# A change to a kernel

A Trainium2 kernel in raw Bass. Each change is traced through the code before it is run; then its result is given, and at the end why.

## The inputs

From the reference program:

~~~python
kernel_name = 'mk_flamingo_gated_d1_seqx_r4_0a0707'
~~~

The reference program's inputs, by name, type and shape:

~~~text
x: float32 [4, 1024, 256]
ctx_768: float32 [4, 154, 192]
mask_BxS2_bk0: bool [4, 154]
g_xattn: float32 [1]
g_ffn: float32 [1]
L0_xattn_W_q: float32 [256, 512]
L0_xattn_W_k: float32 [192, 512]
L0_xattn_W_v: float32 [192, 512]
L0_xattn_W_o: float32 [512, 256]
L0_xattn_b_o: float32 [256]
L0_ffn_gate_w: float32 [32, 256]
L0_ffn_e_bias: float32 [32]
L0_ffn_up_w: float32 [32, 128, 256]
L0_ffn_down_w: float32 [32, 256, 128]
L0_ffn_shared_up_w: float32 [512, 256]
L0_ffn_shared_down_w: float32 [256, 512]
~~~

## The kernel

This version passes the check below. Parts that the changes do not touch are left out, as marked.

~~~python
from contextlib import ExitStack
import concourse.bass as bass
from concourse import mybir
F32 = mybir.dt.float32
BF16 = mybir.dt.bfloat16
I32 = mybir.dt.int32
U32 = mybir.dt.uint32
U8 = mybir.dt.uint8
ALU = mybir.AluOpType
ACT = mybir.ActivationFunctionType
AX_X = mybir.AxisListType.X
P = 128
EPS = 1e-5
BIG = 3.0e38
MASKED = 2.0 ** 100
RSQRT_MAGIC = 1597463007.0
ROUTED_SCALE = 2.5
N_TOK, D = 4096, 256
NB, J = 4, 154
NH, DH, INNER = 8, 64, 512
KC, MC = D // P, INNER // P
NE, NG, GE, TOPG, TOPK = 32, 8, 4, 4, 6
NT = N_TOK // P
TB = 4
NBLK = NT // TB
JP = 160
NCH = NH * JP // P
N_WIN = 8
BANK_H = (3, 2, 3)
BANK_0 = (0, 3, 5)
HALVES = ((0, 4), (1, 5), (2, 6), (3, 7))
REGION = N_TOK + P
N_TILES = 224
N_PAIRS = N_TILES // 2
DUMMY = NE * REGION
WIN = P + J + P
V_SIZE = N_WIN * P
V_AT = NT * D
K_AT = V_AT + NB * V_SIZE
PROB_AT = K_AT + MC * NB * J
Q_AT = PROB_AT + NCH * P
ATT_AT = Q_AT + MC * P
TAIL = NE * 512
RING_BANKS = (0, 1, 2, 3, 4, 5, 7)
FIRST_Q = 11
HEAD_ORDER = ((0, 0), (1, 1), (0, 1), (1, 2), (2, 2), (3, 3), (2, 3), (3, 4), (4, 5), (5, 6), (4, 6), (5, 7), (6, 7),
              (7, 8), (6, 8), (7, 9))
C_EYE, C_IOTA, C_BASE, C_TRI, C_CUM, C_TILE, C_EXP, C_SEG, C_PAD, C_DST = 0, 128, 160, 192, 320, 448, 672, 673, 674, 675
C_UP = C_DST + TB * TOPK
PAUSE = 320
R_ID, R_W, R_TO, R_BASE, ROW = D, D + TOPK, D + 2 * TOPK, D + 3 * TOPK, D + 3 * TOPK + 2
GAP, FULL = 5, 3
DVE_NORM = tuple(t for t in range(10, NT) if t % 4 in (2, 3))
ACT_NORM = tuple(t for t in range(10, NT) if t % 4 in (0, 1))
ROW_0 = DUMMY - TOPK * N_TOK
EARLY, EARLY_PAIRS, XT_EARLY = 8, 8, 6
SEG_END = (EARLY, EARLY, 12, 16, 20, 24, 28, 30, 31, NT)
NSEG = len(SEG_END)
NTAB = -(-NSEG // 4)
C_ALL = C_UP + 4 * NTAB
TABLES = [(4 * a, min(4, NSEG - 4 * a) * NE) for a in range(NTAB)]
DONE = [-(-((TOPK * P * t + NE * (P - 1)) // P) // 2) for t in SEG_END[:-1]]
assert (TOPK * P * EARLY - NE * (P - 1)) // P >= 2 * EARLY_PAIRS
PART_READY = {0: DONE[1], 8: DONE[2], 12: DONE[3], 16: DONE[4], 20: DONE[5], 24: DONE[6]}
PART_LOAD = {DONE[1] + 5 + 12 * t // 5: t for t in range(24)}
PART_LOAD.update({DONE[6] + 5 + 2 * i: 24 + i for i in range(4)})
STORED = sum(p + 13 < N_PAIRS for p in PART_LOAD)
N_EARLY, N_LAST = len(PART_LOAD), NT - SEG_END[6]
ROWS_T, UP, DOWN = 1, 3, 5
LATE = [(i, s) for i in range(FULL, NBLK) for s in range(8) if i >= GAP or s >= 4][:-TB]
SHARED_STEP = {1 + 27 * k // 7: task for k, task in enumerate(LATE)}
def flamingo_block(nc, x, x_t, ctx_t, mask, g_xattn, g_ffn, w_q, w_k, w_v, w_o, b_o, gate_t, e_bias,
                   w_sh, w_moe, consts, out):
    x_tiles = x.rearrange("(t p) d -> p t d", p=P)
    out_tiles = out.rearrange("(t p) d -> t p d", p=P)
    rows = nc.dram_tensor("routed_rows", [DUMMY + NE * P + P, ROW], F32, kind="Internal").ap()
    parts = nc.dram_tensor("token_parts", [TOPK * N_TOK + N_TILES * P, D], F32, kind="Internal").ap()
    part_tiles = parts[0:TOPK * N_TOK, :].rearrange("(t p k) d -> t p (k d)", p=P, k=TOPK)
    with ExitStack() as ctx:
        def sb(name, shape, dt):
            return ctx.enter_context(nc.sbuf_tensor(name, shape, dt))
        def sem(name):
            return ctx.enter_context(nc.semaphore(name))
        ps = ctx.enter_context(nc.psum_tensor("ps", [P, 8, 512], F32))
        x_all = sb("x_all", [P, NT, D], F32)
        big = sb("big", [P, TAIL + 4 * TB * P + TB * ROW + 432], F32)
        xt_in = big[:, 0:V_AT].rearrange("p (t c n) -> p t c n", t=NT, c=KC)
        v_all = [big[:, V_AT + b * V_SIZE:V_AT + (b + 1) * V_SIZE] for b in range(NB)]
# ... lines 89 to 92 left out
        up_sh = w_shared[:, 0:1024].rearrange("p (c s n) -> p c s n", c=KC, s=4)
        down_sh = w_shared[:, 1024:2048].rearrange("p (s n) -> p s n", s=4)
        gate_w = sb("gate_w", [P, KC, NE], F32)
        cst = sb("cst", [P, C_ALL], F32)
# ... lines 97 to 102 left out
        gates = sb("gates", [P, 2], F32)
        tanh_g = sb("tanh_g", [P, 2], F32)
        tri_bf = sb("tri_bf", [P, P], BF16)
        ones_bf = sb("ones_bf", [P, P], BF16)
        pad_row = sb("pad_row", [P, ROW], F32)
        st1 = sb("st1", [P, 4, 6], F32)
        mv1 = sb("mv1", [P, NT, 2], F32)
        rstd1 = sb("rstd1", [P, NT], F32)
        nwt = sb("nwt", [P, 3, NT], F32)
        st2 = sb("st2", [P, 6], F32)
        mask_bf = sb("mask_bf", [P, NB, J], BF16)
        mv2 = sb("mv2", [P, 2 * TB, 2], F32)
        rstd2 = sb("rstd2", [P, TB], F32)
# ... lines 116 to 118 left out
        q_t = [big[:, Q_AT:ATT_AT].rearrange("p (m n) -> p m n", m=MC),
               x_n1[:, :, :].rearrange("p a d -> p (a d)").rearrange("p (m n) -> p m n", m=MC)]
        x_n2 = sb("x_n2", [P, 8, ROW], F32)
        mid = sb("mid", [P, 12 * ROW + 2 * 1024], F32)
        ring = mid[:, 0:12 * ROW].rearrange("p (r j d) -> p r j d", r=6, j=2)
# ... lines 124 to 167 left out
        mask_u8 = picked[:, :, :, :].rearrange("p t k e -> p (t k e)")[:, 0:NB * J // 4].bitcast(U8)
        sel = sb("sel", [P, TB, NE], BF16)
        run = sb("run", [P, (NSEG + 1) * NE], BF16)
# ... lines 171 to 216 left out
        s_mask = sem("mask_row_ready")
# ... lines 218 to 240 left out
        s_x2t = sem("normed_2_t")
        s_up = sem("shared_hidden_psum")
        s_relu = sem("shared_relu")
        s_h = sem("shared_hidden")
        s_dn = sem("shared_out_psum")
        s_acc = sem("shared_added")
        s_dn2 = sem("late_shared_out_psum")
        s_acc2 = sem("late_shared_added")
        s_lg = sem("logits_psum")
        s_le = sem("logits_exp")
# ... lines 251 to 263 left out
        s_zf = sem("padding_cleared")
# ... lines 265 to 267 left out
        s_ewu = sem("expert_up_weights_copied")
        s_eht = sem("expert_hidden_t")
        s_ey = [sem(f"expert_out_by_{e}") for e in ("act", "dve")]
        s_pick = sem("row_weights_ready")
        s_ys = [sem(f"expert_out_scattered_{i}") for i in range(8)]
        s_pl = [sem(f"parts_loaded_{i}") for i in range(3)]
        s_pl2 = [sem(f"late_parts_loaded_{i}") for i in range(N_LAST)]
        s_pp = sem("parts_psum")
        s_pause = sem("scatter_paused")
        s_fin = sem("tile_finished")
        s_st = sem("output_stored")
        norm_sets = [x_n2[:, 0:TB, :], x_n2[:, TB:2 * TB, :], x_n2b, x_n2c]
        def normed_blk(b):
            return norm_sets[b % 3 if b < NBLK - 1 else 3]
        def normed(t):
            return normed_blk(t // TB)[:, t % TB, :]
        def x2t_bank(b, j):
            return 5 if j == 0 else 6 if b < NBLK - 1 else 4
        def xt(p):
            return xt_early[p % 2] if p < XT_EARLY else xt_late[:, p % 2, :]
        block = ctx.enter_context(nc.Block())
        def map_groups():
            for b in range(0, NB, 2):
                for m in range(MC):
                    yield "k", b // 2, m
                for i in range(2):
                    for n in range(2):
                        yield "v", b + i, n
        groups = list(map_groups())
        def saved(eng, g):
            return (g + 2) // 2 if eng == 0 else (g + 1) // 2
        @block.sync
        def _(sp):
            def load_x(i):
                sp.dma_start(x_all[:, 8 * i:8 * i + 8, :], x_tiles[:, 8 * i:8 * i + 8, :]).then_inc(s_x[i], 16)
            def load_x_t(i):
                sp.dma_start(xt_in[:, 8 * i:8 * i + 8, :, :], x_t[:, 8 * i:8 * i + 8, :, :]).then_inc(s_xt[i], 16)
            sp.dma_start(wk, w_k).then_inc(s_wk, 16)
            sp.dma_start(wv, w_v).then_inc(s_wv, 16)
            load_x(0)
            sp.dma_start(wq, w_q).then_inc(s_wq, 16)
            load_x_t(0)
            sp.dma_start(wo, w_o).then_inc(s_wo, 16)
            for i in range(1, 4):
                load_x(i)
                load_x_t(i)
            sp.wait_ge(s_ready, 1)
            sp.dma_start(rows[DUMMY:DUMMY + NE * P, :].rearrange("(t p) d -> p t d", p=P),
                         pad_row[:].unsqueeze(1).broadcast_to([P, NE, ROW])).then_inc(s_zf, 16)
            sp.dma_start(w_shared[:], w_sh).then_inc(s_sh, 16)
            for i in range(2):
                sp.wait_ge(s_hq, NT // 2 * (i + 1))
                sp.dma_start(w_exp[:, 8 * i:8 * i + 8, :], w_moe[:, 8 * i:8 * i + 8, :]).then_inc(s_we[i], 16)
            sp.wait_ge(s_av, NT)
            sp.dma_start(w_exp[:, 16:NE, :], w_moe[:, 16:NE, :]).then_inc(s_we[2], 16)
            sp.wait_ge(s_end, 1)
            regs = [[sp.alloc_register(f"sp_row_{i}_{j}") for j in range(4)] for i in range(4)]
            for q in range(NE // 4):
                sp.load(regs[q % 4], end_i[0:1, 4 * q:4 * q + 4])
                for j in range(4):
                    at = sp.snap(regs[q % 4][j], min_val=0, max_val=DUMMY)
                    sp.dma_start(rows[bass.ds(at, P), :], pad_row[:]).then_inc(s_zf, 16)
            for i in range(EARLY // TB):
                sp.wait_ge(s_sca[i], 16 * 24)
            sp.wait_ge(s_row, 1)
            sp.wait_ge(s_up, 4 * 5)
            def load_rows(p):
                if p % 2 == 0:
                    sp.load(regs[p // 2 % 4], row_i[0:1, 2 * p:2 * p + 4])
                if p >= 6:
                    sp.wait_ge(s_step, ROWS_T + p - 6)
                    sp.wait_ge(s_pick, (p - 6) // 2 + 1)
                for j in range(2):
                    at = sp.snap(regs[p // 2 % 4][p % 2 * 2 + j], min_val=0, max_val=DUMMY + NE * P)
                    sp.dma_start(ring[:, p % 6, j, :], rows[bass.ds(at, P), :]).then_inc(s_ld[p % 6], 16)
            def store(t):
                sp.wait_ge(s_fin, t + 1)
                sp.dma_start(out_tiles[t], x_all[:, t, :]).then_inc(s_st, 16)
            for p in range(N_PAIRS):
                if p == EARLY_PAIRS:
                    for i in range(3):
                        sp.wait_ge(s_sca[i], 16 * 24 * len(range(i, NBLK, 3)))
                    sp.wait_ge(s_zf, 16 * (NE + 1))
                load_rows(p)
                if p - 13 in PART_LOAD:
                    store(PART_LOAD[p - 13])
            sp.wait_ge(s_step, DOWN + N_PAIRS - 1)
            for i in range(N_LAST):
                t = NT - N_LAST + i
                if t in SEG_END:
                    done = DONE[SEG_END.index(t) + 1] if t < SEG_END[-2] else N_PAIRS
                    for j in range(8):
                        sp.wait_ge(s_ys[j], 32 * -(-(done - j) // 8))
                sp.dma_start(sums[:, i, :, :].rearrange("p k d -> p (k d)"), part_tiles[NT - N_LAST + i]).then_inc(s_pl2[i], 16)
            for t in range(STORED, NT - N_LAST):
                store(t)
            sp.wait_ge(s_st, 16 * NT)
        @block.gpsimd
        def _(pool):
# ... lines 367 to 372 left out
            for r in range(3):
                nc.gpsimd.memset(norm_sets[r][:, :, R_BASE:ROW], 0.0)
            nc.gpsimd.memset(run[:], 0.0)
            nc.gpsimd.memset(group_2[:, :, NG:12], -BIG)
# ... lines 377 to 380 left out
            def add_bias(t):
                pool.wait_ge(s_var, t // 2 + 1)
                nc.gpsimd.tensor_tensor(x_all[:, t, :], x_all[:, t, :], bias_o[:], ALU.add).then_inc(s_xb, 1)
            for t in range(8):
                add_bias(t)
            def normalise(T):
                pool.wait_ge(s_rs, T + 1)
                p3 = prob[T % 3].rearrange("p (h j) -> p h j", h=NH)[:, :, 0:J]
                nc.gpsimd.tensor_tensor(p3, p3, rsum[:, T % 2, :].unsqueeze(2).broadcast_to([P, NH, J]),
                                        ALU.mult).then_inc(s_pn, 1)
            paused = [0]
            def pause():
                if paused[0]:
                    pool.wait_ge(s_pause, paused[0])
                else:
                    pool.wait_ge(s_xb, NT)
                paused[0] += 1
                nc.gpsimd.memset(bias_o[:].bitcast(BF16)[:, 0:PAUSE], 0.0).then_inc(s_pause, 1)
            def scatter(i):
                t, k = i // TOPK, i % TOPK
                if t % TB == 0 and k == 0:
                    pool.wait_ge(s_slot, t // TB + 1)
                nc.gpsimd.indirect_dma_start(
                    rows, bass.IndirectOffsetOnAxis(ap=slots[:, t, k:k + 1], axis=0), normed(t), None
                ).then_inc(s_sca[t // TB % 3], 16)
# ... lines 406 to 432 left out
            for p in range(N_PAIRS):
                pool.wait_ge(s_ey[p % 2], p // 2 + 1)
                pool.wait_ge(s_step, min(DOWN + p + 2, N_PAIRS + 4))
                for j in range(2):
                    nc.gpsimd.indirect_dma_start(
                        parts, bass.IndirectOffsetOnAxis(ap=place[:, p // 2 % 8, p % 2 * 2 + j:p % 2 * 2 + j + 1], axis=0),
                        y_sb[p % 8][:, j * D:(j + 1) * D], None,
                        bounds_check=bound, oob_is_err=False).then_inc(s_ys[p % 8], 16)
        @block.scalar
        def _(act):
            A = nc.scalar
# ... lines 444 to 452 left out
            act.dma_start(gate_w[:], gate_t).then_inc(s_const, 16)
            act.dma_start(mask_u8, mask.rearrange("b j -> (b j)").partition_broadcast(P)).then_inc(s_mrow, 16)
            act.wait_ge(s_const, 16 * 6)
            A.activation(tanh_g[:], gates[:], ACT.Tanh).then_inc(s_tanh, 1)
            act.drain()
            def save_q(T):
                act.wait_ge(s_hq, T + 1)
                A.activation(q_t[T % 2].rearrange("p m n -> p (m n)"), ps[:, 6, :], ACT.Copy).then_inc(s_q, 1)
            for g, (kind, b, n) in enumerate(groups):
# ... lines 462 to 467 left out
                if g == 8:
                    act.wait_ge(s_wo, 16)
                    A.activation(wo, wo, ACT.Copy, scale=tanh_g[:, 0:1]).then_inc(s_wos, 1)
                if kind == "k":
                    A.activation(k_all[:, n, 2 * b * J:2 * (b + 1) * J], ps[:, bank, 0:2 * J], ACT.Copy,
                                 scale=DH ** -0.5).then_inc(s_ma, 1)
                else:
                    A.activation(v_all[b][:, 512 * n:512 * n + 512], ps[:, bank, :], ACT.Copy).then_inc(s_ma, 1)
            def exps(T, q):
                if q < 2:
                    act.wait_ge(s_max, 2 * T + q + 1)
                if q == 0 and T >= 3:
                    act.wait_ge(s_ptp, 2 * T - 4)
                for i in range(BANK_H[q]):
                    h = BANK_0[q] + i
                    ins = A.activation(prob[T % 3][:, h * JP:h * JP + J], ps[:, q, i * J:(i + 1) * J], ACT.Exp,
                                       bias=nmax[:, T % 2, h:h + 1], scale=rstd1[:, T:T + 1], accum_out=esum[:, T % 2, h:h + 1])
                ins.then_inc(s_exp, 1)
            def normalise(T):
                act.wait_ge(s_rs, T + 1)
                for h in range(NH):
                    p1 = prob[T % 3][:, h * JP:h * JP + J]
                    ins = A.activation(p1, p1, ACT.Copy, scale=rsum[:, T % 2, h:h + 1])
                ins.then_inc(s_pna, 1)
            def save_prob_t(T, g):
                if g <= 1:
                    act.wait_ge(s_ptp, 2 * T + g + 1)
                if g == 0 and T >= 1:
                    act.wait_ge(s_hq, T + 4)
                n = 256 if g == 2 else 512
                A.activation(prob_t[:, 512 * g:512 * g + n], ps[:, 3 + g % 2, 0:n], ACT.Copy).then_inc(s_pt, 1)
            def save_heads(T):
                act.wait_ge(s_hq, T + 5)
                A.activation(att_t, ps[:, 7, :], ACT.Copy).then_inc(s_at, 1)
            def hidden(i, s):
                act.wait_ge(s_up, 4 * i + s + 1)
                if s == 0 and i >= 2:
                    act.wait_ge(s_dn, 2 * (i - 1))
                h = h_shared[i][:, s, :]
                A.activation(h, ps[:, s, :], ACT.Relu).then_inc(s_relu, 1)
                act.drain()
                A.activation(h, h, ACT.Square).then_inc(s_h, 1)
            def hidden_late(i, s):
                act.wait_ge(s_up, 4 * i + s + 1)
                if s == 0:
                    act.wait_ge(s_dn2, 4 * (i - FULL))
                h = h_late[:, s, :]
                A.activation(h, ps[:, 4, :], ACT.Relu).then_inc(s_relu, 1)
                act.drain()
                A.activation(h, h, ACT.Square).then_inc(s_h, 1)
            def save_x2t(b, j):
                act.wait_ge(s_x2p, b + 1)
                if b == NBLK - 1:
                    act.wait_ge(s_av, NT)
                A.activation(x2t[b][:, :, 256 * j:256 * j + 256].rearrange("p c (t n) -> p c t n", t=2),
                             ps[:, x2t_bank(b, j), :].rearrange("p (t c n) -> p c t n", t=2, c=KC), ACT.Copy).then_inc(s_x2t, 1)
            def logits_exp(b):
                act.wait_ge(s_lg, b + 1)
                if b >= 1:
                    act.wait_ge(s_lt, b)
                A.activation(exp_t[:], ps[:, 5, 0:P], ACT.Exp, scale=-1.0).then_inc(s_le, 1)
# ... lines 529 to 565 left out
            def save_rows_t(p):
                act.wait_ge(s_step, ROWS_T + p)
                if p == XT_EARLY:
                    act.wait_ge(s_sca[1], 16 * 24 * 3)
                A.activation(xt(p), ps[:, p % 2, :], ACT.Copy).then_inc(s_xts, 1)
            regs = [[act.alloc_register(f"act_exp_{i}_{j}") for j in range(4)] for i in range(2)]
            def copy_up(p):
                if p == 0:
                    act.wait_ge(s_row, 1)
                    for i in range(3):
                        act.wait_ge(s_we[i], 16)
                if p % 2 == 0:
                    act.load(regs[p // 2 % 2], exp_i[0:1, 2 * p:2 * p + 4])
                for j in range(2):
                    e = act.snap(regs[p // 2 % 2][p % 2 * 2 + j], min_val=0, max_val=NE - 1)
                    ins = A.activation(w_up[p % 2][:, j, :], w_exp[:, bass.ds(e, 1), 0:256].rearrange("p a n -> p (a n)"), ACT.Copy)
                ins.then_inc(s_ewu, 1)
            def save_out(p):
                act.wait_ge(s_step, DOWN + p)
                act.wait_ge(s_pick, p // 2 + 1)
                if p == 6:
                    act.wait_ge(s_sca[1], 16 * 24 * 2)
                if p >= 8:
                    act.wait_ge(s_ys[p % 8], 32 * (p // 8))
                for j in range(2):
                    ins = A.activation(y_sb[p % 8][:, j * D:(j + 1) * D], ps[:, 6, j * D:(j + 1) * D], ACT.Copy,
                                       scale=pair_w[:, p // 2 % 8, j, 0:1])
                ins.then_inc(s_ey[0], 1)
            def load_parts(t):
                if t in PART_READY:
                    for i in range(8):
                        act.wait_ge(s_ys[i], 32 * -(-(PART_READY[t] - i) // 8))
                if t == 0:
                    act.wait_ge(s_dn2, 4)
                if t >= 3:
                    act.wait_ge(s_fin, t - 2)
                act.dma_start(parts_sb[t % 3].rearrange("p k d -> p (k d)"), part_tiles[t]).then_inc(s_pl[t % 3], 16)
            for p in range(2):
                save_rows_t(p)
                copy_up(p)
            for p in range(N_PAIRS + 2):
                if p + 2 < N_PAIRS:
                    save_rows_t(p + 2)
                    copy_up(p + 2)
                if p >= 2 and p % 2 == 0:
                    save_out(p - 2)
                if p in SHARED_STEP and SHARED_STEP[p][1] < 4:
                    hidden_late(*SHARED_STEP[p])
                if p in PART_LOAD:
                    load_parts(PART_LOAD[p])
            for t in range(NT - N_LAST, NT):
                act.wait_ge(s_fin, t + 1)
                act.dma_start(out_tiles[t], x_all[:, t, :]).then_inc(s_st, 16)
        @block.vector
        def _(dve):
            V = nc.vector
            def newton(var, y, a, half, tmp):
                V.tensor_scalar(a, var, EPS, None, ALU.add)
                V.tensor_scalar(half, var, EPS, -0.5, ALU.add, ALU.mult)
                dve.drain()
                V.tensor_scalar(tmp.bitcast(I32), a.bitcast(I32), 1, None, ALU.logical_shift_right)
                dve.drain()
                V.tensor_scalar(y.bitcast(I32), tmp.bitcast(I32), -1.0, RSQRT_MAGIC, ALU.mult, ALU.add)
                dve.drain()
                for _ in range(3):
                    V.tensor_tensor(a, y, y, ALU.mult)
                    dve.drain()
                    V.tensor_tensor(a, a, half, ALU.mult)
                    dve.drain()
                    V.scalar_tensor_tensor(y, a, 1.5, y, ALU.add, ALU.mult)
                    dve.drain()
            dve.wait_ge(s_const, 16 * 6)
            dve.wait_ge(s_tanh, 1)
            dve.wait_ge(s_mrow, 16)
            V.tensor_scalar(mask_bf[:].rearrange("p b j -> p (b j)"), mask_u8, -1.0, MASKED / DH, ALU.add, ALU.mult).then_inc(s_mask, 1)
            V.tensor_copy(tri_bf[:], cst[:, C_TRI:C_TRI + P])
            V.tensor_scalar(bias_o[:], bias_o[:], tanh_g[:, 0:1], None, ALU.mult)
            dve.wait_ge(s_clr, 1)
            V.memset(pad_row[:, R_BASE:R_BASE + 1], 1.0).then_inc(s_ready, 1)
            def stats(t):
                dve.wait_ge(s_x[t // 8], 16)
                for i in range(2):
                    ins = V.bn_stats(st1[:, t % 4 + i, :], x_all[:, t + i, :])
                ins.then_inc(s_var, 1)
                dve.drain()
                for i in range(2):
                    V.bn_aggr(mv1[:, t + i, :], st1[:, t % 4 + i, :])
            def norm_in_scale(a, b):
                dve.drain()
                n = slice(a, b)
                newton(mv1[:, n, 1], rstd1[:, n], nwt[:, 0, n], nwt[:, 1, n], nwt[:, 2, n])
            for g, (kind, b, n) in enumerate(groups):
                if g % 2 == 0:
# ... lines 659 to 661 left out
                if kind == "k":
                    V.tensor_scalar(k_all[:, n, 2 * b * J:2 * (b + 1) * J], ps[:, bank, 0:2 * J], DH ** -0.5, None,
                                    ALU.mult).then_inc(s_mv, 1)
                else:
                    V.tensor_copy(v_all[b][:, 512 * n:512 * n + 512], ps[:, bank, :]).then_inc(s_mv, 1)
                if g == 3:
# ... lines 668 to 678 left out
            def maxima(T, q):
                if q == 0:
                    dve.wait_ge(s_sc, T + 1)
                h, n = BANK_0[q], BANK_H[q]
                V.tensor_reduce(nmax[:, T % 2, h:h + n], ps[:, q, 0:n * J].rearrange("p (a j) -> p a j", a=n),
                                op=ALU.max, axis=AX_X, negate=True)
            def scale_maxima(T, a, b):
                dve.drain()
                V.tensor_scalar(nmax[:, T % 2, a:b], nmax[:, T % 2, a:b], rstd1[:, T:T + 1], None, ALU.mult).then_inc(s_max, 1)
            def invert(T):
                dve.wait_ge(s_exp, 3 * T + 3)
                V.reciprocal(rsum[:, T % 2, :], esum[:, T % 2, :]).then_inc(s_rs, 1)
            def normalise(T):
                p3 = prob[T % 3].rearrange("p (h j) -> p h j", h=NH)[:, :, 0:J]
                V.tensor_tensor(p3, p3, rsum[:, T % 2, :].unsqueeze(2).broadcast_to([P, NH, J]), ALU.mult).then_inc(s_pnv, 1)
            def residual_add(T):
                dve.wait_ge(s_av, T + 1)
                dve.wait_ge(s_xb, T + 1)
                V.tensor_tensor(x_all[:, T, :], ps[:, 7, 0:D], x_all[:, T, :], ALU.add).then_inc(s_x1, 1)
            def residual_stats(T):
                dve.drain()
                V.bn_stats(st2[:], x_all[:, T, :])
                dve.drain()
                V.bn_aggr(mv2[:, T % (2 * TB), :], st2[:])
            def norm_out(b):
# ... lines 704 to 727 left out
                if b >= 1:
                    V.tensor_scalar(total[:], total[:], tanh_g[:, 1:2], ROUTED_SCALE, ALU.mult, ALU.mult)
                dve.drain()
                V.scalar_tensor_tensor(y, a, 1.5, y, ALU.add, ALU.mult)
                if b >= 1:
                    V.tensor_tensor(r[:, :, R_W:R_W + TOPK], w, total[:].unsqueeze(2).broadcast_to([P, TB, TOPK]),
                                    ALU.mult).then_inc(s_slot, 1)
                dve.drain()
                for _ in range(2):
                    V.tensor_tensor(a, y, y, ALU.mult)
                    dve.drain()
                    V.tensor_tensor(a, a, half, ALU.mult)
                    dve.drain()
                    V.scalar_tensor_tensor(y, a, 1.5, y, ALU.add, ALU.mult)
                    dve.drain()
                if 3 <= b < NBLK - 1:
                    dve.wait_ge(s_x2p, b - 2)
                    dve.wait_ge(s_sca[b % 3], 16 * 24 * (b // 3))
                for i in range(TB):
                    T = TB * b + i
                    V.tensor_scalar(normed(T)[:, 0:D], x_all[:, T, :], mv[:, i, 0:1], rstd2[:, i:i + 1],
                                    ALU.subtract, ALU.mult).then_inc(s_xn2, 1)
            def add_shared(i, h):
                dve.wait_ge(s_dn, 2 * i + h + 1)
                x2 = x_all[:, TB * i + 2 * h:TB * i + 2 * h + 2, :].rearrange("p t d -> p (t d)")
                V.scalar_tensor_tensor(x2, ps[:, 6 + h, :], tanh_g[:, 1:2], x2, ALU.mult, ALU.add).then_inc(s_acc, 1)
            def add_late(t):
                dve.wait_ge(s_dn2, t - TB * FULL + 1)
                V.scalar_tensor_tensor(x_all[:, t, :], ps[:, 5, t % 2 * D:(t % 2 + 1) * D], tanh_g[:, 1:2], x_all[:, t, :],
                                       ALU.mult, ALU.add).then_inc(s_acc2, 1)
            first, other, low, chosen = [grp[:, i, :, :] for i in range(4)]
            def router_scores(b):
                dve.wait_ge(s_lt, b + 1)
                V.tensor_scalar(score[:].rearrange("p t e -> p (t e)"), ps[:, 5, 0:P], 1.0, None, ALU.add)
                dve.drain()
                V.reciprocal(score[:], score[:])
                dve.drain()
                V.tensor_tensor(biased[:], score[:], bias_e[:].unsqueeze(1).broadcast_to([P, TB, NE]), ALU.add)
            def router_groups():
                dve.drain()
                V.tensor_tensor(mx[:], biased[:, :, 0:NE:2], biased[:, :, 1:NE:2], ALU.max)
                V.tensor_tensor(mn[:], biased[:, :, 0:NE:2], biased[:, :, 1:NE:2], ALU.min)
                dve.drain()
                V.tensor_tensor(first, mx[:, :, 0:16:2], mx[:, :, 1:16:2], ALU.max)
                V.tensor_tensor(other, mx[:, :, 0:16:2], mx[:, :, 1:16:2], ALU.min)
                V.tensor_tensor(low, mn[:, :, 0:16:2], mn[:, :, 1:16:2], ALU.max)
                dve.drain()
# ... lines 775 to 778 left out
            def router_select(b):
# ... lines 780 to 789 left out
                V.tensor_tensor(masked[:, :, 0:NE].rearrange("p t (g e) -> p t g e", g=NG),
                                biased[:].rearrange("p t (g e) -> p t g e", g=NG),
                                chosen.unsqueeze(3).broadcast_to([P, TB, NG, GE]), ALU.mult)
                dve.drain()
                V.tensor_scalar(masked[:, :, 0:NE], masked[:, :, 0:NE], 0.0, None, ALU.add)
# ... lines 795 to 804 left out
            def router_slots(b):
                dve.wait_ge(s_rk, b + 1)
                V.tensor_tensor(key[:], ps[:, 5, 0:P].rearrange("p (t e) -> p t e", t=TB),
                                base_e.unsqueeze(1).broadcast_to([P, TB, NE]), ALU.add).then_inc(s_rkr, 1)
                V.tensor_reduce(run_d[:], sel[:].rearrange("p t e -> p e t"), op=ALU.add, axis=AX_X)
                if TB * b + 2 in SEG_END:
# ... lines 811 to 932 left out
            def pick_rows(q):
# ... lines 934 to 937 left out
                r = ring[:, 2 * q % 6:2 * q % 6 + 2, :, :].rearrange("p a j d -> p (a j) d")
                V.tensor_tensor(is_e[:], r[:, :, R_ID:R_ID + TOPK], tile_key[:, 4 * q:4 * q + 4].unsqueeze(2).broadcast_to([P, 4, TOPK]),
                                ALU.is_equal)
                V.tensor_tensor(to_spill[:], r[:, :, R_BASE], spill[:, 4 * q:4 * q + 4], ALU.mult)
                dve.drain()
                V.tensor_tensor(pick[:], r[:, :, R_W:R_W + 2 * TOPK].rearrange("p a (c k) -> p a c k", c=2),
                                is_e[:].unsqueeze(2).broadcast_to([P, 4, 2, TOPK]), ALU.mult)
                dve.drain()
                V.tensor_reduce(pair_w[:, q % 8, :, :], pick[:], op=ALU.add, axis=AX_X)
                dve.drain()
                V.tensor_tensor(place[:, q % 8, :], pair_w[:, q % 8, :, 1], to_spill[:], ALU.add).then_inc(s_pick, 1)
            def relu_square(p):
                dve.wait_ge(s_step, UP + p)
                h, r = ps[:, 2 + p % 2, 0:256], relu[p % 2]
                V.tensor_scalar(r, h, 0.0, None, ALU.max)
                dve.drain()
                V.scalar_tensor_tensor(h_t[:, p % 2, :], h, 0.0, r, ALU.max, ALU.mult).then_inc(s_eht, 1)
            def save_out(p):
                dve.wait_ge(s_step, DOWN + p)
                if p == 7:
                    dve.wait_ge(s_sca[2], 16 * 24 * 2)
                if p >= 8:
                    dve.wait_ge(s_ys[p % 8], 32 * (p // 8))
                w = pair_w[:, p // 2 % 8, 2:4, 0]
                V.tensor_tensor(y_sb[p % 8].rearrange("p (j d) -> p j d", j=2),
                                ps[:, 7, :].rearrange("p (j d) -> p j d", j=2),
                                w.unsqueeze(2).broadcast_to([P, 2, D]), ALU.mult).then_inc(s_ey[1], 1)
            def add_parts(t, step):
                g = parts_sb[t % 3]
                if step == 0:
                    dve.wait_ge(s_pl[t % 3], 16 * (t // 3 + 1))
                    V.tensor_tensor(g[:, 0:3, :], g[:, 0:3, :], g[:, 3:6, :], ALU.add)
                elif step == 1:
                    V.tensor_tensor(g[:, 0, :], g[:, 0, :], g[:, 1, :], ALU.add)
                    V.tensor_tensor(x_all[:, t, :], x_all[:, t, :], g[:, 2, :], ALU.add)
                else:
                    V.tensor_tensor(x_all[:, t, :], x_all[:, t, :], g[:, 0, :], ALU.add).then_inc(s_fin, 1)
            for p in range(N_PAIRS + 2):
                if p < N_PAIRS:
                    relu_square(p)
                if p >= 3 and p % 2:
                    save_out(p - 2)
                if p % 2 == 0 and p < N_PAIRS:
                    pick_rows(p // 2)
                if p in SHARED_STEP and SHARED_STEP[p][1] >= 4:
                    add_late(TB * SHARED_STEP[p][0] + SHARED_STEP[p][1] - 4)
                for step in (2, 1, 0):
                    if p - 3 - step in PART_LOAD:
                        add_parts(PART_LOAD[p - 3 - step], step)
                        dve.drain()
            for p, t in PART_LOAD.items():
                for step in range(3):
                    if p + 3 + step > N_PAIRS + 1:
                        add_parts(t, step)
                        dve.drain()
            for t in range(NT - TB, NT):
                add_late(t)
            dve.drain()
            for t in range(NT - N_LAST, NT):
                g = sums[:, t - NT + N_LAST, :, :]
                dve.wait_ge(s_pl2[t - NT + N_LAST], 16)
                V.tensor_tensor(g[:, 0, :], g[:, 0, :], g[:, 1, :], ALU.add)
                dve.drain()
                V.tensor_tensor(x_all[:, t, :], x_all[:, t, :], g[:, 0, :], ALU.add)
                dve.drain()
                dve.wait_ge(s_pp, t - NT + N_LAST + 1)
                V.tensor_tensor(x_all[:, t, :], ps[:, t % 4, 0:D], x_all[:, t, :], ALU.add).then_inc(s_fin, 1)
        @block.tensor
        def _(pe):
            M = nc.tensor.matmul
            pe.wait_ge(s_clr, 1)
            pe.wait_ge(s_wk, 16)
            def queries(T):
                if T % 8 == 0:
                    pe.wait_ge(s_xt[T // 8], 16)
                if T >= 1:
                    pe.wait_ge(s_q, T)
                if T >= 9 and T % TB == 1:
                    pe.wait_ge(s_x2t, 2 * ((T - 9) // TB) + 2)
                for m in range(MC):
                    for c in range(KC):
                        ins = M(ps[:, 6, m * P:(m + 1) * P], wq[:, c, m * P:(m + 1) * P], xt_in[:, T, c, :],
                                start=c == 0, stop=c == KC - 1, skip_group_check=True)
                return ins
            for g, (kind, b, n) in enumerate(groups):
                bank = RING_BANKS[g % 7]
                if g >= 7:
                    pe.wait_ge((s_ma, s_mv)[(g - 7) % 2], saved((g - 7) % 2, g - 7))
                if kind == "k":
                    if n == 0:
                        pe.wait_ge(s_ctx[b], 32)
                    for c in range(2):
                        ins = M(ps[:, bank, 0:2 * J], wk[:, c, n * P:(n + 1) * P], ctx_w[:, c, 2 * b:2 * b + 2, P:P + J],
                                start=c == 0, stop=c == 1)
                else:
                    if b == 0 and n == 0:
                        pe.wait_ge(s_wv, 16)
                    for w in range(4 * n, 4 * n + 4):
                        h, ch = w // 2, (w + 1) // 2
                        win = P + ch * P - h * JP
                        for c in range(2):
                            ins = M(ps[:, bank, w % 4 * P:(w % 4 + 1) * P], ctx_w[:, c, b, win:win + P],
                                    wv[:, c, :].rearrange("p (g n) -> p g n", g=2)[:, :, h * DH:(h + 1) * DH],
                                    start=c == 0, stop=c == 1, skip_group_check=True)
                ins.then_inc(s_mp, 1)
                if g == FIRST_Q - 2:
                    pe.wait_ge(s_wq, 16)
                    for c in range(KC):
                        ins = M(ps[:, 6, :], mean_w, wq[:, c, :], start=c == 0, stop=c == KC - 1)
                    ins.then_inc(s_wm, 1)
                if g == FIRST_Q + 2:
                    pe.wait_ge(s_wc, 1)
                    queries(0).then_inc(s_hq, 1)
            queries(1).then_inc(s_hq, 1)
            pe.wait_ge(s_ma, saved(0, len(groups) - 1))
            pe.wait_ge(s_mv, saved(1, len(groups) - 1))
            pe.wait_ge(s_mask, 1)
            def bank_free(T, q):
                if T >= 1:
                    pe.wait_ge(s_exp, 3 * T - 2 + q)
            def mask_row(b, q):
                r = slice(0, DH) if q == 0 else slice(DH, 2 * DH)
                return M(ps[:, q, 0:BANK_H[q] * J].rearrange("p (h j) -> p h j", j=J), ones_bf[r, :],
                         mask_bf[r, b:b + 1, :].broadcast_to([DH, BANK_H[q], J]), start=True, stop=False,
                         skip_group_check=True)
            def head(T, m, half):
                b = T // (NT // NB)
                h = HALVES[m][half]
                q = 0 if h < BANK_0[1] else 1 if h < BANK_0[2] else 2
                r = slice(half * DH, (half + 1) * DH)
                at = (h - BANK_0[q]) * J
                return M(ps[:, q, at:at + J], q_t[T % 2][r, m, :], k_all[r, m, b * J:(b + 1) * J], start=False, stop=True,
                         skip_group_check=True)
            def scores(T):
                b = T // (NT // NB)
                pe.wait_ge(s_q, T + 1)
                bank_free(T, 1)
                mask_row(b, 1)
                bank_free(T, 2)
                mask_row(b, 0)
                mask_row(b, 2)
                head(T, 0, 0)
# ... lines 1080 to 1086 left out
            def probs_t(T, g):
                if g == 0:
                    if T in DVE_NORM:
                        pe.wait_ge(s_pnv, DVE_NORM.index(T) + 1)
                    elif T in ACT_NORM:
                        pe.wait_ge(s_pna, ACT_NORM.index(T) + 1)
                    else:
                        pe.wait_ge(s_pn, T + 1)
                    if T >= 1:
                        pe.wait_ge(s_pt, 3 * T)
                elif g == 2:
                    pe.wait_ge(s_pt, 3 * T + 1)
                for c in range(4 * g, min(4 * g + 4, NCH)):
# ... lines 1100 to 1103 left out
            def heads_out(T):
                b = T // (NT // NB)
                if T >= 1:
                    pe.wait_ge(s_x1, T)
                for i, (h, c) in enumerate(HEAD_ORDER):
                    if i in (0, 7, 13):
                        pe.wait_ge(s_pt, 3 * T + (0, 7, 13).index(i) + 1)
                    at = (h % 4 + c % 5) * P + h // 4 * DH
                    ins = M(ps[h % 2 * DH:(h % 2 + 1) * DH, 7, h // 2 * P:(h // 2 + 1) * P], v_all[b][:, at:at + DH],
                            prob_t[:, c * P:(c + 1) * P], start=c * P <= h * JP, stop=(c + 1) * P >= h * JP + J,
                            skip_group_check=True)
                ins.then_inc(s_hq, 1)
            def attn_out(T):
                pe.wait_ge(s_at, T + 1)
                if T == 0:
                    pe.wait_ge(s_wos, 1)
                for m in range(MC):
                    ins = M(ps[:, 7, 0:D], att_t[:, m * P:(m + 1) * P], wo[:, m, :], start=m == 0, stop=m == MC - 1,
                            skip_group_check=True)
                ins.then_inc(s_av, 1)
            def normed_2_t(b, j):
# ... lines 1125 to 1131 left out
                for i in range(2):
                    T = TB * b + 2 * j + i
# ... lines 1134 to 1138 left out
            def logits(b):
                pe.wait_ge(s_x2t, 2 * b + 2)
                for c in range(KC):
                    for i in range(TB):
                        ins = M(ps[i * NE:(i + 1) * NE, 5, 0:P], gate_w[:, c, :], x2t[b][:, c, i * P:(i + 1) * P],
                                start=c == 0, stop=c == KC - 1, skip_group_check=True)
                ins.then_inc(s_lg, 1)
            def logits_t(b):
                pe.wait_ge(s_le, b + 1)
                nc.tensor.transpose(ps[:, 5, 0:P], exp_t[:], ident).then_inc(s_lt, 1)
            def ranks(b):
                pe.wait_ge(s_sel, b + 1)
                if b >= 1:
                    pe.wait_ge(s_slot, b)
                o = ps[:, 5, 0:P].rearrange("p (t e) -> p t e", t=TB)
                M(o, tri_bf[:], sel[:], start=True, stop=False, skip_group_check=True)
                M(o, ones_bf[:], live.unsqueeze(1).broadcast_to([P, TB, NE]), start=False, stop=False, skip_group_check=True)
                for i in range(TB - 1):
                    ins = M(o[:, i + 1:TB, :], ones_bf[:], sel[:, i:i + 1, :].broadcast_to([P, TB - 1 - i, NE]),
                            start=False, stop=i == TB - 2, skip_group_check=True)
                ins.then_inc(s_rk, 1)
            def up(i, s):
                if i == 0 and s == 0:
                    pe.wait_ge(s_sh, 16)
                    pe.wait_ge(s_exp, 3 * NT)
                if i == 0 and s == 3:
                    pe.wait_ge(s_pt, 3 * NT)
                if s == 0:
# ... lines 1167 to 1169 left out
                for c in range(KC):
                    ins = M(ps[:, s, :], up_sh[:, c, s, :], x2t[i][:, c, :], start=c == 0, stop=c == KC - 1)
                ins.then_inc(s_up, 1)
            def down(i, h):
                if h == 0:
                    pe.wait_ge(s_h, 4 * i + 4)
                if i == 0:
                    pe.wait_ge((s_q, s_x1)[h], NT)
                else:
                    pe.wait_ge(s_acc, 2 * i - 1 + h)
                for t in (2 * h, 2 * h + 1):
                    for s in range(4):
                        ins = M(ps[:, 6 + h, t % 2 * D:(t % 2 + 1) * D], h_shared[i][:, s, t * P:(t + 1) * P], down_sh[:, s, :],
                                start=s == 0, stop=s == 3, skip_group_check=True)
                ins.then_inc(s_dn, 1)
            def up_late(i, s):
                if s == 0:
                    pe.wait_ge(s_x2t, 2 * i + 2)
                pe.wait_ge(s_relu, 4 * i + s)
                for c in range(KC):
                    ins = M(ps[:, 4, :], up_sh[:, c, s, :], x2t[i][:, c, :], start=c == 0, stop=c == KC - 1)
                ins.then_inc(s_up, 1)
            def down_late(t):
                if t % TB == 0:
                    pe.wait_ge(s_h, t + TB)
                if t > TB * FULL:
                    pe.wait_ge(s_acc2, t - TB * FULL)
                h = h_odd if t // TB == FULL else h_late
                for s in range(4):
                    ins = M(ps[:, 5, t % 2 * D:(t % 2 + 1) * D], h[:, s, t % TB * P:(t % TB + 1) * P], down_sh[:, s, :],
                            start=s == 0, stop=s == 3, skip_group_check=True)
                ins.then_inc(s_dn2, 1)
            for T in range(NT + 3):
                if T < NT:
                    scores(T)
                elif T == NT + 1:
                    for s in range(3):
                        up(0, s)
                elif T == NT + 2:
                    up(0, 3)
                if 2 <= T < NT + 2:
                    probs_t(T - 2, 0)
                if T % 4 == 3 and T >= 7:
                    normed_2_t((T - 7) // 4, 0)
                    normed_2_t((T - 7) // 4, 1)
                if T >= 3:
                    attn_out(T - 3)
                if T % 4 == 1 and T >= 9:
                    ranks((T - 9) // 4)
                if 2 <= T < NT + 2:
                    probs_t(T - 2, 1)
                    probs_t(T - 2, 2)
                if T + 2 < NT:
                    ins = queries(T + 2)
                    if T < 2:
                        ins.then_inc(s_hq, 1)
                if T % 4 == 3 and T >= 7:
                    logits((T - 7) // 4)
                if 2 <= T < NT + 2:
                    heads_out(T - 2)
                if T % 4 == 3 and T >= 7:
                    logits_t((T - 7) // 4)
            for s in range(4):
# ... lines 1233 to 1248 left out
            for a, (s, n) in enumerate(TABLES):
                for i in range(2):
                    at = 2 * (i * NTAB + a)
                    M(ps[0:n, 4, at:at + 2], run[:, (s + 1 - i) * NE:(s + 1 - i) * NE + n], ones_bf[:, 0:2], start=True, stop=True,
                      skip_group_check=True)
            M(ps[:, 4, 32:32 + NE], ones_bf[:], live, start=True, stop=True, skip_group_check=True).then_inc(s_cnt, 1)
            down(2, 1)
            pe.wait_ge(s_til, 1)
# ... lines 1257 to 1281 left out
            def rows_t(p):
                pe.wait_ge(s_ld[p % 6], 32 * (p // 6 + 1))
                if p == 0:
                    pe.wait_ge(s_relu, 4 * GAP)
                for j in range(2):
                    for c in range(KC):
                        ins = nc.tensor.transpose(ps[:, p % 2, j * 256 + c * P:j * 256 + (c + 1) * P],
                                                  ring[:, p % 6, j, c * P:(c + 1) * P], ident)
                return ins
            def expert(p, j):
                return pe.snap(regs[p // 2 % 2][p % 2 * 2 + j], min_val=0, max_val=NE - 1)
            def expert_up(p):
                pe.wait_ge(s_xts, p + 1)
                pe.wait_ge(s_ewu, p + 1)
                for j in range(2):
                    for c in range(KC):
                        ins = M(ps[:, 2 + p % 2, j * P:(j + 1) * P], w_up[p % 2][:, j, c * P:(c + 1) * P],
                                xt(p)[:, j * 256 + c * P:j * 256 + (c + 1) * P],
                                start=c == 0, stop=c == KC - 1, skip_group_check=True)
                return ins
            def expert_down(p):
# ... lines 1303 to 1305 left out
                if p < 2:
                    pe.wait_ge(s_acc, 2 * FULL - 1 + p)
                else:
                    pe.wait_ge(s_ey[p % 2], p // 2)
# ... lines 1310 to 1338 left out
_INS = ["x", "x_t", "ctx_t", "mask", "g_xattn", "g_ffn", "w_q", "w_k", "w_v", "w_o", "b_o", "gate_t", "e_bias",
        "w_sh", "w_moe", "consts"]
def kernel(x, ctx_768, mask_BxS2_bk0, g_xattn, g_ffn, L0_xattn_W_q, L0_xattn_W_k, L0_xattn_W_v, L0_xattn_W_o,
# ... lines 1342 to 1349 left out
    def by_rows(a, chunks):
        a = np.asarray(a, f32)
        full = np.zeros((chunks * P, a.shape[1]), f32)
        full[:a.shape[0]] = a
        return full.reshape(chunks, P, -1).transpose(1, 0, 2)
    def by_halves(a):
        a = np.asarray(a, f32)
        return a.reshape(a.shape[0], NH, DH)[:, [h for pair in HALVES for h in pair], :].reshape(a.shape[0], -1)
    up, down = np.asarray(L0_ffn_up_w), np.asarray(L0_ffn_down_w)
# ... lines 1359 to 1392 left out
    for name in _INS:
        a = np.ascontiguousarray(arrays[name])
        feeds[f"in_{name}"] = a
        args.append(nc.dram_tensor(f"in_{name}", a.shape, mybir.dt.from_np(a.dtype), kind="ExternalInput").ap())
    out = nc.dram_tensor("out", arrays["x"].shape, F32, kind="ExternalOutput").ap()
# ... lines 1398 to 1401 left out
~~~

## The check

Each version is built for the chip and then run in the instruction-level simulator with its race detector on. The run must end, and the outputs must be finite and agree with the reference within bounds. A version can fail by a data race, a semaphore race, a deadlock, NaN or inf, wrong values, a read of memory that it has not written, or a refusal by the build. The simulator fills memory that was never written with NaN and refuses most reads of bytes that still belong to an earlier tile.

## Change 1, to the kernel above

~~~diff
--- before.py
+++ after.py
@@ -64,6 +64,7 @@
 PART_READY = {0: DONE[1], 8: DONE[2], 12: DONE[3], 16: DONE[4], 20: DONE[5], 24: DONE[6]}
 PART_LOAD = {DONE[1] + 5 + 12 * t // 5: t for t in range(24)}
 PART_LOAD.update({DONE[6] + 5 + 2 * i: 24 + i for i in range(4)})
+LEFT = [(t, step) for p, t in PART_LOAD.items() for step in range(3) if p + 3 + step > N_PAIRS + 1]
 STORED = sum(p + 13 < N_PAIRS for p in PART_LOAD)
 N_EARLY, N_LAST = len(PART_LOAD), NT - SEG_END[6]
 ROWS_T, UP, DOWN = 1, 3, 5
@@ -322,15 +323,17 @@
             sp.dma_start(w_exp[:, 16:NE, :], w_moe[:, 16:NE, :]).then_inc(s_we[2], 16)
             sp.wait_ge(s_end, 1)
             regs = [[sp.alloc_register(f"sp_row_{i}_{j}") for j in range(4)] for i in range(4)]
-            for q in range(NE // 4):
+            def pad_ends(q):
                 sp.load(regs[q % 4], end_i[0:1, 4 * q:4 * q + 4])
                 for j in range(4):
                     at = sp.snap(regs[q % 4][j], min_val=0, max_val=DUMMY)
                     sp.dma_start(rows[bass.ds(at, P), :], pad_row[:]).then_inc(s_zf, 16)
+            for q in range(4):
+                pad_ends(q)
             for i in range(EARLY // TB):
                 sp.wait_ge(s_sca[i], 16 * 24)
             sp.wait_ge(s_row, 1)
-            sp.wait_ge(s_up, 4 * 5)
+            sp.wait_ge(s_up, 4 * 4)
             def load_rows(p):
                 if p % 2 == 0:
                     sp.load(regs[p // 2 % 4], row_i[0:1, 2 * p:2 * p + 4])
@@ -344,6 +347,10 @@
                 sp.wait_ge(s_fin, t + 1)
                 sp.dma_start(out_tiles[t], x_all[:, t, :]).then_inc(s_st, 16)
             for p in range(N_PAIRS):
+                if p == 2048 // (2 * ROW):
+                    for q in range(4, NE // 4):
+                        pad_ends(q)
+                    sp.wait_ge(s_up, 4 * 5)
                 if p == EARLY_PAIRS:
                     for i in range(3):
                         sp.wait_ge(s_sca[i], 16 * 24 * len(range(i, NBLK, 3)))
@@ -637,7 +644,7 @@
             dve.wait_ge(s_const, 16 * 6)
             dve.wait_ge(s_tanh, 1)
             dve.wait_ge(s_mrow, 16)
-            V.tensor_scalar(mask_bf[:].rearrange("p b j -> p (b j)"), mask_u8, -1.0, MASKED / DH, ALU.add, ALU.mult).then_inc(s_mask, 1)
+            V.tensor_scalar(mask_bf[:].rearrange("p b j -> p (b j)"), mask_u8, -1.0, MASKED / 32, ALU.add, ALU.mult).then_inc(s_mask, 1)
             V.tensor_copy(tri_bf[:], cst[:, C_TRI:C_TRI + P])
             V.tensor_scalar(bias_o[:], bias_o[:], tanh_g[:, 0:1], None, ALU.mult)
             dve.wait_ge(s_clr, 1)
@@ -985,13 +992,15 @@
                     if p - 3 - step in PART_LOAD:
                         add_parts(PART_LOAD[p - 3 - step], step)
                         dve.drain()
-            for p, t in PART_LOAD.items():
-                for step in range(3):
-                    if p + 3 + step > N_PAIRS + 1:
-                        add_parts(t, step)
-                        dve.drain()
-            for t in range(NT - TB, NT):
-                add_late(t)
+            late = [t for t, step in LEFT if step == 0]
+            add_late(NT - TB)
+            for t, step in LEFT:
+                add_parts(t, step)
+                dve.drain()
+                if step == 2 and t == late[0]:
+                    add_late(NT - TB + 1)
+            add_late(NT - TB + 2)
+            add_late(NT - TB + 3)
             dve.drain()
             for t in range(NT - N_LAST, NT):
                 g = sums[:, t - NT + N_LAST, :, :]
@@ -1056,9 +1065,9 @@
                 if T >= 1:
                     pe.wait_ge(s_exp, 3 * T - 2 + q)
             def mask_row(b, q):
-                r = slice(0, DH) if q == 0 else slice(DH, 2 * DH)
+                r = (slice(0, 32), slice(64, 96), slice(96, 128))[q]
                 return M(ps[:, q, 0:BANK_H[q] * J].rearrange("p (h j) -> p h j", j=J), ones_bf[r, :],
-                         mask_bf[r, b:b + 1, :].broadcast_to([DH, BANK_H[q], J]), start=True, stop=False,
+                         mask_bf[r, b:b + 1, :].broadcast_to([32, BANK_H[q], J]), start=True, stop=False,
                          skip_group_check=True)
             def head(T, m, half):
                 b = T // (NT // NB)
@@ -1192,8 +1201,8 @@
             def down_late(t):
                 if t % TB == 0:
                     pe.wait_ge(s_h, t + TB)
-                if t > TB * FULL:
-                    pe.wait_ge(s_acc2, t - TB * FULL)
+                if t >= TB * FULL + 2:
+                    pe.wait_ge(s_acc2, t - TB * FULL - 1)
                 h = h_odd if t // TB == FULL else h_late
                 for s in range(4):
                     ins = M(ps[:, 5, t % 2 * D:(t % 2 + 1) * D], h[:, s, t % TB * P:(t % TB + 1) * P], down_sh[:, s, :],
~~~

### Trace

1. The diff, in order.
   - Constants: a new Python list LEFT, built from PART_LOAD.
   - sync: the eight end-padding groups are split. q=0..3 stay in place, and q=4..7 move inside the pair loop at `p == 2048 // (2 * ROW)`. The wait on s_up drops from 20 to 16 before the loop, with 20 waited at the new place. Touches regs, end_i, row_i, rows, ring, s_zf, s_up.
   - vector: the mask scale becomes MASKED / 32 (mask_bf).
   - vector tail: the last add_late calls are interleaved with the leftover add_parts (bank 5, x_all, s_acc2, s_fin).
   - tensor: mask_row contracts over 32 partitions in three row slices (banks 0 to 2).
   - tensor: down_late waits for one fewer s_acc2 and starts waiting at t=14 (bank 5).

2. LEFT. SEG_END[6]=28 gives (768*28 + 4064)//128: the ceiling of 25568/128 is 200, so DONE[6]=100. The last PART_LOAD keys are 105, 107, 109, 111 for t=24..27. N_PAIRS+1=113. Key 109 leaves step 2 (114), key 111 leaves steps 0, 1, 2 (114 to 116), and key 107 reaches only 112. LEFT is [(26,2),(27,0),(27,1),(27,2)], the old loop's order, so s_fin is still raised in tile order.

3. Which trip holds the moved padding? ROW = 256+18+2 = 276, and 2048//552 = 3. Pairs 0, 1, 2 fill ring columns 0 to 1655, while pair 3 covers 1656 to 2207. The weakened wait therefore lets only columns below 2048 be written after s_up 16, and 20 is waited before pair 3. The aliases of `mid` are in lines left out, so that part stays open and carries little weight.

4. Registers across the moved block. `regs` has four groups of four. load_rows loads only for even p: `sp.load(regs[p // 2 % 4], row_i[0:1, 2 * p:2 * p + 4])`.
   - p=0 loads regs[0] with row_i[0:4]; p=1 uses its elements 2 and 3.
   - p=2 loads regs[1] with row_i[4:8] and uses elements 0 and 1. p=3 is meant to use elements 2 and 3, which are row_i[6] and row_i[7].
   - At p=3, before load_rows(3), pad_ends(4..7) runs. q=4 loads regs[0], q=5 loads regs[1] with end_i[20:24], q=6 regs[2], q=7 regs[3].

   Does anything reload regs[1] before pair 3? The index 3 is odd, so `if p % 2 == 0` is false. The snap in load_rows(3) takes regs[1][2] and regs[1][3], which now hold end_i[22] and end_i[23]. The insertion point cuts a register pair in half.

5. What does pair 3 then read? pad_ends(5) with j=2 issues `sp.dma_start(rows[bass.ds(at, P), :], pad_row[:])` at end_i[22], and j=3 at end_i[23]. load_rows(3) issues reads of rows[end_i[22]:+128] and rows[end_i[23]:+128], exactly the bytes just being written. Between them stand the padding DMAs of q=6 and q=7 and `sp.wait_ge(s_up, 4 * 5)`, which counts matmuls. The s_zf wait comes only at p == EARLY_PAIRS = 8. Does sharing the sync queue order them? The Trainium skill, in the DMA page, says two DMAs through the same engine or queue are not ordered, and a dependent read must wait for the first one's completion semaphore. So this is an unordered write and read of DRAM on every schedule.

6. Consequence if the race were not reported: pair 3 would hold padding rows whose R_BASE column is 1.0, so their places tend to the spill area, and the 256 real rows of row_i[6] and row_i[7] would never reach parts. Those token parts would stay unwritten or wrong. Details of pick_rows are partly left out.

7. s_zf count: DUMMY padding gives 16, and 32 end paddings give 512, issued by p=3. The wait at p=8 for 16*33=528 still can be met. No hang from here. The ring reads of p=0..2 need early scatters, still waited by `sp.wait_ge(s_sca[i], 16 * 24)`.

8. Mask. The value is (0-1)*2^100/32 per partition, and 32 partitions sum to -2^100, the same total as 64 partitions of 2^100/64. Both are powers of two, exact in bf16. Slices 0:32, 64:96, 96:128 start on multiples of 32, and lhs and rhs use the same slice. mask_bf and ones_bf cover 128 partitions, and the output shape is unchanged. The values match.

9. down_late. It writes `ps[:, 5, t % 2 * D:...]`, and add_late(t) reads the same half of bank 5.
   - t=12, 13: no s_acc2 wait. t=14: waits 1 (add_late(12) done). t=28: waits 15. t=29: waits 16, meaning add_late(27) is done. t=31: waits 18.
   - Same bytes: t=29 overwrites the half of t=27, which is consumed. That part is sound.

   Does the other half matter? add_late(28) on vector starts once s_dn2 reaches 17, which down_late(28) itself raises. down_late(29) needs only s_acc2 16. Nothing printed holds down_late(29) until add_late(28) has read bank 5; previously s_acc2 17 did. The Trainium skill, in the PSUM page, says a TensorE write and a VectorE read of one bank and quadrant collide even at disjoint columns, and asks for ordering by bank. All four quadrants are touched.

10. Could the pair loop order those accesses for the earlier tiles? The keys of SHARED_STEP are 3 or 4 apart, and PE's dependence on vector goes through expert_down's partly omitted waits and relu_square. At the tail no such step remains after the loop, so the conflict in step 9 stands for tiles 28/29 to 30/31, though the calls themselves are in lines left out.

11. Tail order on vector: add_late(28), (26,2), (27,0..2), add_late(29), add_late(30), add_late(31). down_late(30) needs s_acc2 17, raised by add_late(28). down_late(31) needs 18, raised by add_late(29). s_dn2 is reached each time before it is waited on, so no cycle appears. add_late touches x_all[28..31] and add_parts x_all[26] and x_all[27]; these are disjoint, and a drain precedes the last loop.

12. Weighing. The first fault met is at pair 3 on sync: clobbered registers direct a read onto rows whose padding write is in flight, with no semaphore between. The second is the unordered sharing of bank 5 by down_late and add_late. Both are unordered accesses. Wrong or NaN values would follow from the lost rows if neither were reported. The forecast is a data race.

Verdict before the run: it fails with a data race (chance of passing: 3 in 100).

### Result

The version failed with a data race.

~~~text
RaceCondition: Single-core race (core 0)
READ(routed_rows) without proper synchronization with prior op WRITE(routed_rows) that updates padding_cleared to 384, but this READ only waited on padding_cleared >= 16. Both are SDMA packets (numbered per (queue, engine) ring, over the whole run, in the order their producers registered them): prior is packets on HWDGE queue of SP (qSPDynamicHW) engines 0,1,2,3,4,5,6,7,8,9,10,11,12,13,14,15 (#45 on engine 0); current is packets on HWDGE queue of SP (qSPDynamicHW) engines 0,1,2,3,4,5,6,7,8,9,10,11,12,13,14,15 (#55 on engine 0): same ring (engine 0), but no packet from #45 up to (not including) [cut]
Prior Instruction I-288 :  SP DMACopy out=[dt.float32@routed_rows_set:R[SP_tmp_286][[276, 128], [1, 276]], R64[SP_bcreg1_lo:SP_bcreg1_hi]] in=[dt.float32@pad_row_set:[[276, 128], [1, 276]], R64[SP_bcreg1_lo:SP_bcreg1_hi]] queue=qSPDynamicHW mode=Copy oob_is_err=True cce_op=AluOpType.bypass single_packet=False ant_dge_precooked=True  update:S[padding_cleared]+=16
Current Instruction I-361 :  SP DMACopy out=[dt.float32@mid_set+1656:[[5360, 128], [1, 276]], R64[SP_bcreg0_lo:SP_bcreg0_hi]] in=[dt.float32@routed_rows_set:R[SP_tmp_359][[276, 128], [1, 276]], R64[SP_bcreg0_lo:SP_bcreg0_hi]] queue=qSPDynamicHW mode=Copy oob_is_err=True cce_op=AluOpType.bypass single_packet=False ant_dge_precooked=True  update:S[rows_loaded_3]+=16
~~~

## Trying a fix

Steps 4 and 5 found it. The prior write's 384 is 16 plus 23 end paddings, so q=5, j=2, at end_i[22]. The current read fills column 1656, 3 * 552: pair 3, j=0, through the overwritten regs[1][2]. The ring explanation is cut.

~~~diff
--- before.py
+++ after.py
@@ -349,7 +349,8 @@
             for p in range(N_PAIRS):
                 if p == 2048 // (2 * ROW):
+                    sp.wait_ge(s_up, 4 * 5)
+                if p == 4:
                     for q in range(4, NE // 4):
                         pad_ends(q)
-                    sp.wait_ge(s_up, 4 * 5)
                 if p == EARLY_PAIRS:
                     for i in range(3):
~~~

Pair 3 now uses row_i[6] and row_i[7]; pairs 4 and 6 reload regs[2] and regs[3] after the padding. The s_up 20 wait stays before pair 3, and s_zf still reaches 528 before pair 8. Pairs 0 to 7 never waited for end padding before, so disjoint rows are likely. The main risk is bank 5 in step 9, a chip hazard this patch leaves, which the check may report; the left-out aliases of mid are the other. Chance of passing: 74 in 100.

The patched version failed with a data race.

~~~text
PsumBankConflict: PSUM bank conflict (core 0): DVE READ(ps) and the earlier PE WRITE(ps) both use PSUM bank 5, partitions 0-31, and nothing orders them: the earlier instruction is PE instruction #3149 and engine DVE is only synchronized with PE instructions through #3145. Two engines may not access one 2048-byte PSUM bank within the same 32-partition quadrant at the same time, reads included and whether or not their bytes overlap (here partitions 0-127 on PE and 0-127 on DVE): the bank is one single-ported RAM per partition and the hardware does not arbitrate. On trn2 the NEFF runs to completion and NRT reports TRAINIUM_NC_ERROR_TYPE_PSUM_COLLISION (NRT_EXEC_COMPLETED_WITH_ERR, code 1004), a colliding read can return corrupted data and a colliding Activation or DVE write is mostly dropped; measured for every pairing of a PE write, an Activation read or write and a DVE read or write in one block, clean across quadrants and across banks. Order the two with a semaphore wait, or put them on different banks. (neuron-cc's scheduler fences such pairs, in a pass concourse does not run; Tile 
~~~

### A second try, on top of the first

The first fault is gone, and another that it hid now shows. The message says that DVE reads bank 5 while ordered with PE only through #3145, so PE write #3149 is unordered. Four matmuls apart fits one down_late call, likely down_late(t) and down_late(t + 1). add_late(t) waits for s_dn2 at t - 11, raised by down_late(t). The changed wait, t - TB * FULL - 1, lets down_late(t + 1) start at s_acc2 t - 12, which add_late(t - 1) already raises. Its other 256-column half still lies in bank 5, across all 128 partitions, as step 9 found. A repair can hold each down_late until the preceding add_late has read. The halves share a bank, so the old wait serves. The message's end is cut.

~~~diff
--- before.py
+++ after.py
@@ -1203,6 +1203,6 @@
                 if t % TB == 0:
                     pe.wait_ge(s_h, t + TB)
-                if t >= TB * FULL + 2:
-                    pe.wait_ge(s_acc2, t - TB * FULL - 1)
+                if t > TB * FULL:
+                    pe.wait_ge(s_acc2, t - TB * FULL)
                 h = h_odd if t // TB == FULL else h_late
                 for s in range(4):
~~~

down_late(t + 1) now waits for s_acc2 t - 11, which add_late(t) raises, so no later PE write meets that read. The tail still closes: add_late(28) precedes the leftover parts, whose adds need nothing from down_late(29), and each later add_late releases the next call. The kept mask, padding and tail changes leave their counts alone. A remaining risk is an overlap in the left-out aliases of mid after the earlier s_up 16 wait. Chance of passing: 87 in 100.

The patched version passed the check.

The last run confirms that both reported races are gone. It was not run on a chip. The patch cures both faults: pair 3 uses its own row numbers, and bank 5 is again handed over one call at a time. It gives up the overlap in down_late, and pads for q=4..7 one pair later. The first try could have padded at p = 2. The message names bank 5, a PE write and a DVE read. That these were down_late(t + 1) and add_late(t) is inferred, since the calls of down_late are in lines left out.

## Why change 1 failed

Two rules decide the case. By the code's register reuse, a group loaded at an even pair is live until the odd pair has read it. Before the change all padding was issued ahead of p = 0, and each even pair reloaded its group. A chip would be harmed too: even if the DMAs happened to land in order, pair 3 would load the wrong rows (not run).

The second rule is the one on banks in the Trainium skill's PSUM page: two engines need an order for each bank and quadrant, whatever columns they touch. Before the change down_late waited for every earlier add_late, which kept the two halves of the bank apart in time.

The trace in hindsight. Steps 4, 5 and 9 decided it, and all three hold. Step 2 rounds in the wrong place: the code floors 25568 / 128 to 199 and then rounds half of that up, which still gives DONE[6] = 100. The first run stopped at pair 3 and confirmed steps 4 and 5. Once that fault was gone, the next run reported the shared bank of step 9. Its message names no tile, but its numbers, #3145 and #3149, are four apart, which fits two calls back to back, as 28 and 29 of step 9 are.

Steps 3, 9 and 10 leaned in part on left-out lines (the aliases of mid, the late calls, expert_down). The patched version passed with the s_up wait of 16 before the loop kept. Step 6's consequences were not run.

To carry over. When a block that loads rotating registers is moved into a loop that does not reload them on every trip, check which group is live at the insertion trip. Check also that any DRAM rows then read have had their write's completion semaphore waited on. When a wait on PSUM is relaxed because two engines use different columns, check that the accesses lie in different banks or different quadrants, or that something else orders them.
